# A change to a kernel

A Trainium2 kernel in Tile for eight cores. Each change is traced through the code before it is run; then its result is given, and at the end why.

## The inputs

From the reference program:

~~~python
kernel_name = 'mk_xattn_seq_d1_seqx_r4_1e631f'
~~~

The reference program's inputs, by name, type and shape, before any split over the cores:

~~~text
x: bfloat16 [32, 256, 256]
ctx_768: bfloat16 [32, 256, 192]
L0_xattn_ln1_g: bfloat16 [256]
L0_xattn_ln1_b: bfloat16 [256]
L0_xattn_ln2_g: bfloat16 [256]
L0_xattn_ln2_b: bfloat16 [256]
L0_xattn_ln3_g: bfloat16 [256]
L0_xattn_ln3_b: bfloat16 [256]
L0_xattn_sa_wq: bfloat16 [256, 1024]
L0_xattn_sa_wk: bfloat16 [256, 1024]
L0_xattn_sa_wv: bfloat16 [256, 1024]
L0_xattn_sa_wo: bfloat16 [1024, 256]
L0_xattn_sa_bo: bfloat16 [256]
L0_xattn_ca_wq: bfloat16 [256, 1024]
L0_xattn_ca_wk: bfloat16 [192, 1024]
L0_xattn_ca_wv: bfloat16 [192, 1024]
L0_xattn_ca_wo: bfloat16 [1024, 256]
L0_xattn_ca_bo: bfloat16 [256]
L0_xattn_ff_w1: bfloat16 [256, 2048]
L0_xattn_ff_b1: bfloat16 [2048]
L0_xattn_ff_w2: bfloat16 [1024, 256]
L0_xattn_ff_b2: bfloat16 [256]
~~~

## The kernel

This version passes the check below.

~~~python
import concourse.bass as bass
import concourse.tile as tile
from concourse import mybir
from concourse.masks import make_identity
BF = mybir.dt.bfloat16
F32 = mybir.dt.float32
ACTF = mybir.ActivationFunctionType
OP = mybir.AluOpType
ET = mybir.EngineType
NB = 4
LO, HI = 1e-20, 1e20
P = 128
GROUPS = [list(range(8))]
def input_shard_spec():
    s = (("core_a", "core_b", "hbm"), None, None)
    return {"x": s, "ctx_768": s}
def kernel(tc, ins, outs):
    nc = tc.nc
    I = {k.replace("L0_xattn_", ""): v for k, v in ins.items()}
    out = outs[0]
    V, A, T, G = nc.vector, nc.scalar, nc.tensor, nc.gpsimd
    out_v = out[:, :, :].rearrange("(r b) (p i) d -> b p r (i d)", b=NB, i=2)
    from contextlib import ExitStack
    with ExitStack() as es:
        const = es.enter_context(tc.sbuf_pool(name="const", bufs=1))
        work = es.enter_context(tc.sbuf_pool(name="work", bufs=2))
        ptp = es.enter_context(tc.sbuf_pool(name="ptp", bufs=4))
        keep = es.enter_context(tc.sbuf_pool(name="keep", bufs=NB))
        ps_s = es.enter_context(tc.psum_pool(name="ps_s", bufs=2))
        ps_o = es.enter_context(tc.psum_pool(name="ps_o", bufs=1))
        ps_m = es.enter_context(tc.psum_pool(name="ps_m", bufs=3))
        xin = const.tile([P, NB, 2, 256], BF, name="xin")
        cin = const.tile([P, NB, 2, 192], BF, name="cin")
        x_v = I["x"][:, :, :].rearrange("b (p i) d -> p b (i d)", i=2)
        c_v = I["ctx_768"][:, :, :].rearrange("b (p i) d -> p b (i d)", i=2)
        def load_x(a, z):
            nc.sync.dma_start(out=xin[:, a:z].rearrange("p b i d -> p b (i d)"), in_=x_v[:, a:z])
        def wload(name, kp, eng):
            w = I[name]
            K, N = w.shape
            t = const.tile([kp, K // kp, N], BF, name="w_" + name)
            eng.dma_start(out=t[:], in_=w[:, :].rearrange("(k p) n -> p k n", p=kp))
            return t
        def wload_ctx(name, eng):
            w = I[name]
            t = const.tile([P, 2, 1024], BF, name="w_" + name)
            eng.dma_start(out=t[:, 0, :], in_=w[0:128, :])
            eng.dma_start(out=t[0:64, 1, :], in_=w[128:192, :])
            return t
        vec1 = const.tile([4, P], BF, name="vec1")
        vec2 = const.tile([24, P], BF, name="vec2")
        def load_vec(dst, nm):
            A.dma_start(out=dst, in_=I[nm][:].rearrange("(k p) -> k p", p=P))
        load_x(0, 1)
        load_vec(vec1[0:2, :], "ln1_g")
        wq = wload("sa_wq", P, nc.sync)
        load_vec(vec1[2:4, :], "ln1_b")
        wk = wload("sa_wk", P, nc.sync)
        wv = wload("sa_wv", P, nc.sync)
        load_x(1, 4)
        nc.sync.dma_start(out=cin[:].rearrange("p b i d -> p b (i d)"), in_=c_v)
        bob = {}
        def load_bias(nm):
            t = const.tile([P, 256], BF, name="b_" + nm)
            A.dma_start(out=t[:], in_=I[nm][:].partition_broadcast(P))
            bob[nm] = t
        load_bias("sa_bo")
        cwk = wload_ctx("ca_wk", nc.sync)
        cwv = wload_ctx("ca_wv", nc.sync)
        wo = wload("sa_wo", P, nc.sync)
        load_vec(vec2[0:2, :], "ln2_g")
        load_vec(vec2[2:4, :], "ln2_b")
        cwq = wload("ca_wq", P, nc.sync)
        load_bias("ca_bo")
        cwo = wload("ca_wo", P, nc.sync)
        load_vec(vec2[4:6, :], "ln3_g")
        load_vec(vec2[6:8, :], "ln3_b")
        load_vec(vec2[8:24, :], "ff_b1")
        load_bias("ff_b2")
        w1 = wload("ff_w1", P, nc.sync)
        w2 = wload("ff_w2", P, nc.sync)
        ident = const.tile([P, P], BF, name="ident")
        make_identity(nc, ident[:])
        mhalf = const.tile([P, 2], F32, name="mhalf")
        G.memset(mhalf[:], -0.5)
        cols1 = const.tile([P, 4], F32, name="cols1")
        cols2 = const.tile([P, 24], F32, name="cols2")
        vaug = {}
        for w in ("s", "c"):
            for n in range(2):
                t = const.tile([P, 2, 16, 65], BF, name=f"vaug{w}{n}")
                vaug[w, n] = t
        cTt = []
        for n in range(2):
            t = const.tile([P, 2, 256], BF, name=f"cT{n}")
            cTt.append(t)
        rz = const.tile([P, 2, NB, 4, 2, 4], F32, name="rz")
        every = [const.tile([P, 8, 528 - 16 * b], BF, name=f"every{b}") for b in range(2)]
        flag = const.tile([1, 1], mybir.dt.int32, name="flag")
        red = const.tile([P, 2], F32, name="red")
        redb = const.tile([P, 1], BF, name="redb")
        tm = {}
        class St(dict):
            def __init__(self, b):
                self.b = b
            def __setitem__(self, k, v):
                tm[self.b, k] = clk.pe
                dict.__setitem__(self, k, v)
        def aged(b, key, dt):
            return lambda: (b, key) in tm and clk.pe - tm[b, key] >= dt
        S = [St(b) for b in range(NB)]
        def vec_cols(dst, src, n):
            pv = ps_m.tile([P, 24], BF, name="pm")
            T.transpose(pv[:, :n], src[:], ident[:n, :n])
            V.tensor_copy(dst[:], pv[:, :n])
        class Clock:
            def __init__(self):
                self.pe = self.a = self.v = 0.0
            def act(self, c):
                self.a = max(self.a, self.pe) + c
            def dve(self, c):
                self.v = max(self.v, self.pe) + c
            def mm(self, units):
                self.pe += units * 0.262
        clk = Clock()
        def ln_stats(x):
            st = work.tile([P, 2, 6], F32, name="st", bufs=4)
            mv = work.tile([P, 2, 2], F32, name="mv", bufs=4)
            for i in range(2):
                V.bn_stats(st[:, i, :], x[:, i, :])
            for i in range(2):
                V.bn_aggr(mv[:, i, :], st[:, i, :])
            clk.dve(1.0)
            rs = work.tile([P, 2], F32, name="rs", bufs=4)
            G.tensor_scalar_add(rs[:], mv[:, :, 1], 1e-5)
            G.tensor_tensor(rs[:], rs[:], mhalf[:], op=OP.pow)
            return x, mv, rs
        def ln_apply(x, mv, rs, name):
            clk.dve(0.66)
            xn = keep.tile([P, 2, 256], BF, name=name)
            for i in range(2):
                V.tensor_scalar(xn[:, i, :], x[:, i, :], mv[:, i, 0:1], rs[:, i : i + 1], op0=OP.subtract, op1=OP.mult)
            return xn
        def ln_T(xn, c, gi, tag):
            pt = ps_m.tile([P, 2, 256], BF, name="pm")
            for k in range(2):
                for i in range(2):
                    T.transpose(pt[:, k, i * P : (i + 1) * P], xn[:, i, k * P : (k + 1) * P], ident[:])
            clk.dve(0.65)
            hT = work.tile([P, 2, 256], BF, name="hT" + tag[:3])
            for k in range(2):
                V.tensor_scalar(hT[:, k, :], pt[:, k, :], c[:, gi + k : gi + k + 1], c[:, gi + 2 + k : gi + 3 + k], op0=OP.mult, op1=OP.add)
            return hT
        def evac(eng, o, i):
            fa = max(clk.a, clk.pe) + 0.478
            fv = max(clk.v, clk.pe) + 0.598
            if fa <= fv:
                clk.a = fa
                A.copy(o, i)
            else:
                clk.v = fv
                V.tensor_copy(o, i)
        def add_bias(x, bias, name, nb):
            t = keep.tile([P, 2, 256], F32, name=name, bufs=nb)
            for i in range(2):
                G.tensor_tensor(t[:, i, :], x[:, i, :], bias[:], op=OP.add)
            return t
        def c_projT(b, key, src, w, kp, c, eng):
            def f():
                hT = S[b][src]
                ps = ps_m.tile([P, 2, 256], F32, name="pm")
                for j in range(2):
                    m = 2 * c + j
                    for k in range(2):
                        T.matmul(ps[:, j, :], lhsT=w[:, k, m * P : (m + 1) * P], rhs=hT[:kp, k, :], start=k == 0, stop=k == 1)
                t = work.tile([P, 2, 256], BF, name=f"{key}{c}")
                evac(eng, t[:], ps[:])
                S[b][key, c] = t
            return (2, f, aged(b, src, 1.2))
        def c_projV(b, a, src, w, kp, i, n, eng):
            def f():
                hT = S[b][src]
                t = vaug[a, b % 2]
                ps = ps_m.tile([P, 8, 64], F32, name="pm")
                for k in range(2):
                    T.matmul(ps[:].rearrange("p a b -> p (a b)"), lhsT=hT[:kp, k, i * P : (i + 1) * P], rhs=w[:, k, n * 512 : (n + 1) * 512], start=k == 0, stop=k == 1)
                evac(eng, t[:, i, n * 8 : (n + 1) * 8, 0:64], ps[:])
            return (2, f, aged(b, src, 1.2))
        def c_ln1(b):
            def f():
                x = xin[:, b]
                S[b]["st1"] = ln_stats(x)
                if b:
                    S[b]["xb0"] = add_bias(x, bob["sa_bo"], "xb0", 4)
            return (0, f, lambda: True)
        def c_st(b, n):
            def f():
                S[b][f"st{n}"] = ln_stats(S[b][f"yst{n}"])
            return (0, f, aged(b, f"yst{n}", 0.3))
        def c_xn(b, n):
            def f():
                S[b][f"xn{n}"] = ln_apply(*S[b][f"st{n}"], f"xn{n}")
            return (0, f, aged(b, f"st{n}", 2.0))
        def c_lnT(b, src, dst, c, gi):
            def f():
                S[b][dst] = ln_T(S[b][src], c, gi, dst)
            return (1.2, f, aged(b, src, 1.2))
        def c_ctxT(b):
            def f():
                ptc = ps_m.tile([P, 2, 256], BF, name="pm")
                cT = cTt[b % 2]
                for k in range(2):
                    for i in range(2):
                        kp = P - 64 * k
                        T.transpose(ptc[:kp, k, i * P : (i + 1) * P], cin[:, b, i, k * P : k * P + kp], ident[:])
                V.tensor_copy(cT[:, 0, :], ptc[:, 0, :])
                V.tensor_copy(cT[:64, 1, :], ptc[:64, 1, :])
                clk.dve(0.5)
                S[b]["cT"] = cT
            return (1.2, f, lambda: True)
        def c_oT(a, b, g):
            def f():
                osb = S[b]["osb", a, g]
                pt = ps_m.tile([P, 2, 256], BF, name="pm")
                for m in range(2):
                    for i in range(2):
                        T.transpose(pt[:, m, i * P : (i + 1) * P], osb[:, i, m * P : (m + 1) * P], ident[:])
                t = work.tile([P, 2, 256], BF, name=f"oT{g}")
                V.tensor_copy(t[:], pt[:])
                clk.dve(0.331)
                S[b]["oT", a, g] = t
            return (1.0, f, lambda: True)
        ys = {}
        def ybuf(b):
            if b not in ys:
                ys[b] = work.tile([P, 528], BF, name="y")
            return ys[b]
        def check_z():
            t = work.tile([P, 2, 256], F32, name="x1")
            r = rz[:].rearrange("p a b g i h -> p (a b g i h)")
            V.tensor_scalar(t[:, 0, :], r, LO, None, op0=OP.is_ge)
            V.scalar_tensor_tensor(t[:, 1, :], r, HI, t[:, 0, :], op0=OP.is_le, op1=OP.mult, accum_out=red[:, 0:1])
            V.tensor_scalar(ybuf(2)[:, 512:528], red[:, 0:1].to_broadcast([P, 16]), 255.5, None, op0=OP.is_lt)
        def any_bad():
            V.tensor_reduce(red[:, 1:2], every[0][:, :, 512:528], axis=mybir.AxisListType.XY, op=OP.add)
            V.tensor_copy(redb[:], red[:, 1:2])
            pf = ps_m.tile([1, 1], F32, name="pm")
            T.matmul(pf[:], lhsT=redb[:], rhs=vaug["s", 0][:, 0, 0, 64:65], start=True, stop=True)
            V.tensor_scalar(flag[:], pf[:], 0.5, None, op0=OP.is_gt)
        def mm_out(b, lhs, w, res, name, dt):
            ps = ps_m.tile([P, 2, 256], F32, name="pm")
            for i in range(2):
                for m in range(8):
                    T.matmul(ps[:, i, :], lhsT=lhs(m)[:, i * P : (i + 1) * P], rhs=w[:, m, :], start=m == 0, stop=m == 7)
            clk.dve(0.602)
            y = work.tile([P, 2, 256], dt, name=name) if dt == F32 else ybuf(b)
            yv = y[:] if dt == F32 else y[:, 0:512].rearrange("p (i d) -> p i d", i=2)
            V.tensor_tensor(yv, ps[:], S[b][res][:], op=OP.add)
            return y
        ready_op = set()
        def c_oproj(a, b):
            def f():
                w, bias, res, xo, xbn = ((wo, "ca_bo", "xb0", "st2", "xb1"), (cwo, "ff_b2", "xb1", "st3", "xb2"))[a]
                x1 = mm_out(b, lambda m: S[b]["oT", a, m // 2][:, m % 2, :], w, res, f"x{a + 1}", F32)
                S[b]["y" + xo] = x1
                S[b][xbn] = add_bias(x1, bob[bias], xbn, 2 + a)
            return (8, f, lambda: (a, b) in ready_op)
        def c_ff1(b, m):
            def f():
                if m == 0:
                    S[b]["gT"] = [work.tile([P, 256], BF, name=f"gT{q}") for q in range(8)]
                hT = S[b]["hT3"]
                pg = ps_m.tile([P, 2, 256], F32, name="pm")
                for j, mm in enumerate((m + 8, m)):
                    for k in range(2):
                        T.matmul(pg[:, j, :], lhsT=w1[:, k, mm * P : (mm + 1) * P], rhs=hT[:, k, :], start=k == 0, stop=k == 1)
                clk.act(0.36)
                clk.dve(0.4)
                ge = ptp.tile([P, 256], BF, name="ge")
                A.activation(ge[:], pg[:, 0, :], ACTF.Gelu, bias=cols2[:, 8 + 8 + m : 9 + 8 + m])
                V.scalar_tensor_tensor(S[b]["gT"][m][:], pg[:, 1, :], cols2[:, 8 + m : 9 + m], ge[:], op0=OP.add, op1=OP.mult)
            return (2, f, lambda: True)
        def c_ff2(b):
            def f():
                y = mm_out(b, lambda m: S[b]["gT"][m], w2, "xb2", "y", BF)
                n = 528 if b == 2 else 512
                dst = every[b % 2][:] if n == 528 or b % 2 else every[0][:, :, 0:512]
                with tc.collective(replica_groups=GROUPS, shared_outs=[dst], sems=1) as cc:
                    (recv,) = cc.sems
                    inc = cc.remote_dma_broadcast_einops(dst, y[:, 0:n], remote_sem=recv, repeat="R p f -> S p R f")
                    cc.wait_inc(recv, inc, acquire=[dst])
                nc.sync.dma_start(out=out_v[b], in_=every[b % 2][:, :, 0:512])
            return (8, f, lambda: True)
        def scores(a, b, g):
            q, k = (("q", "k"), ("cq", "ck"))[a]
            qT, kT = S[b][q, g], S[b][k, g]
            pTs = []
            pss = []
            clk.mm(5)
            clk.act(1.85)
            for mm in range(2):
                ps = ps_s.tile([P, 2, 2, 256], F32, name="ps")
                for jt in range(2):
                    for h in range(2):
                        T.matmul(ps[:, h, jt, :], lhsT=kT[h * 64 : h * 64 + 64, mm, jt * P : (jt + 1) * P], rhs=qT[h * 64 : h * 64 + 64, mm, :], start=True, stop=True)
                pss.append(ps)
            for mm in range(2):
                pT = ptp.tile([P, 2, 2, 256], BF, name="pT")
                A.activation(pT[:], pss[mm][:], ACTF.Exp, scale=0.125)
                pTs.append(pT)
            return pTs
        def av(a, b, g, pTs, i):
            va = vaug["sc"[a], b % 2]
            if i == 0:
                S[b]["osb", a, g] = work.tile([P, 2, 256], BF, name="osb")
            osb = S[b]["osb", a, g]
            po = ps_o.tile([P, 4, 65], F32, name="po")
            for mm in range(2):
                for h in range(2):
                    for jt in range(2):
                        T.matmul(po[:, 2 * mm + h, :], lhsT=pTs[mm][:, h, jt, i * P : (i + 1) * P], rhs=va[:, jt, 4 * g + 2 * mm + h, :], start=jt == 0, stop=jt == 1)
            clk.mm(2)
            clk.dve(0.55)
            r = rz[:, a, b, g, i, :]
            V.reciprocal(r, po[:, :, 64])
            V.tensor_tensor(osb[:, i, :].rearrange("p (h d) -> p h d", d=64), po[:, :, 0:64], r.unsqueeze(2).to_broadcast([P, 4, 64]), op=OP.mult)
        def attn_safe(a, b, g):
            q, k = (("q", "k"), ("cq", "ck"))[a]
            qT, kT, va = S[b][q, g], S[b][k, g], vaug["sc"[a], b % 2]
            osb = S[b]["osb", a, g] = work.tile([P, 2, 256], BF, name="osb")
            for i in range(2):
                ps = ps_s.tile([P, 2, 2, 256], F32, name="ps")
                for mm in range(2):
                    for h in range(2):
                        T.matmul(ps[:, h, mm, :], lhsT=qT[h * 64 : h * 64 + 64, mm, i * P : (i + 1) * P], rhs=kT[h * 64 : h * 64 + 64, mm, :], start=True, stop=True)
                mx = work.tile([P, 2, 2], F32, name="st", bufs=4)
                V.tensor_reduce(mx[:], ps[:], axis=mybir.AxisListType.X, op=OP.max)
                V.tensor_scalar_mul(mx[:], mx[:], -0.125)
                pr = ptp.tile([P, 2, 2, 256], BF, name="pT")
                for mm in range(2):
                    for h in range(2):
                        A.activation(pr[:, h, mm, :], ps[:, h, mm, :], ACTF.Exp, bias=mx[:, h, mm : mm + 1], scale=0.125)
                pt = ps_m.tile([P, 8, P], BF, name="pm")
                for n in range(8):
                    h, mm, jt = n // 4, n // 2 % 2, n % 2
                    T.transpose(pt[:, n, :], pr[:, h, mm, jt * P : (jt + 1) * P], ident[:])
                pT = ptp.tile([P, 8, P], BF, name="pT")
                V.tensor_copy(pT[:], pt[:])
                po = ps_o.tile([P, 4, 65], F32, name="po")
                for n in range(8):
                    h, mm, jt = n // 4, n // 2 % 2, n % 2
                    T.matmul(po[:, 2 * mm + h, :], lhsT=pT[:, n, :], rhs=va[:, jt, 4 * g + 2 * mm + h, :], start=jt == 0, stop=jt == 1)
                r = rz[:, a, b, g, i, :]
                V.reciprocal(r, po[:, :, 64])
                V.tensor_tensor(osb[:, i, :].rearrange("p (h d) -> p h d", d=64), po[:, :, 0:64], r.unsqueeze(2).to_broadcast([P, 4, 64]), op=OP.mult)
        def run(l):
            for c, f, _ in l:
                f()
                clk.mm(c)
        todo = []
        def add(release, deadline, chunk):
            todo.append((deadline, len(todo), release, chunk))
        phases = [(0, 0), (0, 1), (1, 0), (0, 2), (1, 1), (0, 3), (1, 2), (1, 3)]
        at = {p: 4 * n for n, p in enumerate(phases)}
        for b in range(NB):
            t = at[0, b]
            old = at[0, b - 2] if b > 1 else -9
            if b:
                add(0, max(t - 5, 1), c_ln1(b))
                add(0, t - 3, c_xn(b, 1))
                add(0, t - 2, c_lnT(b, "xn1", "hT1", cols1, 0))
            for c in range(4):
                if b or c:
                    add(old + c, t + c - 0.5, c_projT(b, "q", "hT1", wq, P, c, "v"))
                    add(old + c, t + c - 0.5, c_projT(b, "k", "hT1", wk, P, c, "a"))
            for n in range(2):
                for i in range(2):
                    add(old + 5, t + 2 * n + 0.9, c_projV(b, "s", "hT1", wv, P, i, n, "a"))
            ro = t + 5
            t = at[1, b]
            old = at[1, b - 2] if b > 1 else -9
            d0 = max(t - 4, ro + 1)
            add(old + 4, t - 4.5, c_ctxT(b))
            add(ro, d0, c_oproj(0, b))
            add(ro, d0 + 0.5, c_st(b, 2))
            add(ro, min(d0 + 1, t - 1), c_xn(b, 2))
            add(ro, min(d0 + 1.5, t - 1), c_lnT(b, "xn2", "hT2", cols2, 0))
            for c in range(4):
                add(old + c, t + c - 1, c_projT(b, "ck", "cT", cwk, P, c, "a"))
                add(old + c, t + c - 0.5, c_projT(b, "cq", "hT2", cwq, P, c, "a"))
            for n in range(2):
                for i in range(2):
                    add(old + 5, t + 2 * n + 0.5, c_projV(b, "c", "cT", cwv, P, i, n, "a"))
            if b < 3:
                ro = t + 5
                d0 = min(t + 9, 25) if b < 2 else 30
                add(ro, d0, c_oproj(1, b))
                add(ro, d0 + 0.5, c_st(b, 3))
                add(ro, d0 + 1, c_xn(b, 3))
                add(30 if b == 2 else ro, d0 + 1.5, c_lnT(b, "xn3", f"hT3_{b}", cols2, 4))
        todo.sort(key=lambda x: x[:2])
        left = [sum(x[3][0] for x in todo) - 9.2]
        def pop(cyc, quota, force):
            spent = 0
            nz = 0
            while todo and (spent < quota or force):
                n = None
                for j, (d, _, rl, (c, f, r)) in enumerate(todo):
                    if force and d > cyc + 1.01:
                        break
                    if (c == 0 and nz) or rl > cyc:
                        continue
                    if r():
                        n = j
                        break
                if n is None:
                    if not force or todo[0][0] > cyc + 1.01:
                        break
                    n = 0
                d, _, rl, (c, f, r) = todo.pop(n)
                f()
                nz = c == 0
                clk.mm(c)
                left[0] -= c
                spent += c
            return spent
        with tc.manual_schedule(engines={ET.PE, ET.Activation, ET.DVE, ET.Pool}):
            S[0]["st1"] = ln_stats(xin[:, 0])
            vec_cols(cols1, vec1, 4)
            run([c_xn(0, 1), c_lnT(0, "xn1", "hT1", cols1, 0)])
            for t in vaug.values():
                G.memset(t[:, :, :, 64:65], 1.0)
            for t in [cwk, cwv] + cTt:
                G.memset(t[64:128, 1, :], 0.0)
            run([c_projT(0, "q", "hT1", wq, P, 0, "v"), c_projT(0, "k", "hT1", wk, P, 0, "a")])
            pend = None
            late = None
            for cyc in range(32):
                a, b = phases[cyc // 4]
                g = cyc % 4
                pT = scores(a, b, g)
                isl = {28: 0, 30: 1}.get(cyc)
                budget = left[0] / max(28 - cyc, 1)
                sp = 0
                if pend is not None:
                    pa, pb, pg, ppT = pend
                    av(pa, pb, pg, ppT, 0)
                    if late is not None:
                        run([c_oT(*late)])
                        if late[2] == 3:
                            ready_op.add(late[:2])
                    sp += pop(cyc, budget / 2, False)
                    av(pa, pb, pg, ppT, 1)
                    late = (pa, pb, pg)
                else:
                    vec_cols(cols2, vec2, 24)
                    S[0]["xb0"] = add_bias(xin[:, 0], bob["sa_bo"], "xb0", 4)
                if isl is not None:
                    S[isl]["hT3"] = S[isl][f"hT3_{isl}"]
                    run([c_ff1(isl, m) for m in range(8)])
                elif cyc in (29, 31):
                    run([c_ff2(cyc // 2 - 14)])
                else:
                    pop(cyc, budget - sp, False)
                pop(cyc, 0, True)
                pend = (a, b, g, pT)
            assert not todo, todo
            pa, pb, pg, ppT = pend
            S[2]["hT3"] = S[2]["hT3_2"]
            av(pa, pb, pg, ppT, 0)
            run([c_oT(*late)])
            run([c_ff1(2, 0)])
            av(pa, pb, pg, ppT, 1)
            run([c_ff1(2, m) for m in range(1, 3)])
            run([c_oT(pa, pb, pg)])
            run([c_ff1(2, 3)])
            run([c_oproj(1, 3)])
            check_z()
            run([c_ff1(2, 4), c_st(3, 3)])
            run([c_ff1(2, m) for m in range(5, 8)])
            run([c_ff2(2), c_xn(3, 3)])
            run([c_lnT(3, "xn3", "hT3", cols2, 4)])
            run([c_ff1(3, m) for m in range(8)])
            run([c_ff2(3)])
            any_bad()
        ys.clear()
        bad = nc.values_load(flag[0:1, 0:1], min_val=0, max_val=1)
        with tc.If(bad > 0):
            for b in range(NB):
                S[b] = St(b)
                run([c_ln1(b)])
                if not b:
                    S[0]["xb0"] = add_bias(xin[:, 0], bob["sa_bo"], "xb0", 4)
                run([c_xn(b, 1), c_lnT(b, "xn1", "hT1", cols1, 0)])
                for c in range(4):
                    run([c_projT(b, "q", "hT1", wq, P, c, "v"), c_projT(b, "k", "hT1", wk, P, c, "a")])
                run([c_projV(b, "s", "hT1", wv, P, i, n, "a") for n in range(2) for i in range(2)])
                run([c_ctxT(b)])
                run([c_projT(b, "ck", "cT", cwk, P, c, "a") for c in range(4)])
                run([c_projV(b, "c", "cT", cwv, P, i, n, "a") for n in range(2) for i in range(2)])
                for a in range(2):
                    if a:
                        run([c_st(b, 2), c_xn(b, 2), c_lnT(b, "xn2", "hT2", cols2, 0)])
                        run([c_projT(b, "cq", "hT2", cwq, P, c, "a") for c in range(4)])
                    for g in range(4):
                        attn_safe(a, b, g)
                        run([c_oT(a, b, g)])
                    run([c_oproj(a, b)])
                run([c_st(b, 3), c_xn(b, 3), c_lnT(b, "xn3", "hT3", cols2, 4)])
                run([c_ff1(b, m) for m in range(8)])
                if b == 2:
                    G.memset(ybuf(2)[:, 512:528], 0.0)
                run([c_ff2(b)])
~~~

## The check

Each version is built for the chip and then run in the instruction-level simulator with its race detector on. The run must end, and the outputs must be finite and agree with the reference within bounds. A version can fail by a data race, a semaphore race, a deadlock, NaN or inf, wrong values, a read of memory that it has not written, or a refusal by the build. The simulator fills memory that was never written with NaN and refuses most reads of bytes that still belong to an earlier tile. Tile gives a tile its slot at its first write; tiles of one tag take their slots in the order in which the code first writes them, while other ready work may be reordered; a deadlock over slots is found when the kernel is built.

## Change 1, to the kernel above

~~~diff
--- before.py
+++ after.py
@@ -95,7 +95,7 @@
             t = const.tile([P, 2, 256], BF, name=f"cT{n}")
             cTt.append(t)
         rz = const.tile([P, 2, NB, 4, 2, 4], F32, name="rz")
-        every = [const.tile([P, 8, 528 - 16 * b], BF, name=f"every{b}") for b in range(2)]
+        every = [const.tile([P, 8, 512 + 16 * b], BF, name=f"every{b}") for b in range(2)]
         flag = const.tile([1, 1], mybir.dt.int32, name="flag")
         red = const.tile([P, 2], F32, name="red")
         redb = const.tile([P, 1], BF, name="redb")
@@ -240,9 +240,9 @@
             r = rz[:].rearrange("p a b g i h -> p (a b g i h)")
             V.tensor_scalar(t[:, 0, :], r, LO, None, op0=OP.is_ge)
             V.scalar_tensor_tensor(t[:, 1, :], r, HI, t[:, 0, :], op0=OP.is_le, op1=OP.mult, accum_out=red[:, 0:1])
-            V.tensor_scalar(ybuf(2)[:, 512:528], red[:, 0:1].to_broadcast([P, 16]), 255.5, None, op0=OP.is_lt)
+            V.tensor_scalar(ybuf(1)[:, 512:528], red[:, 0:1].to_broadcast([P, 16]), 255.5, None, op0=OP.is_lt)
         def any_bad():
-            V.tensor_reduce(red[:, 1:2], every[0][:, :, 512:528], axis=mybir.AxisListType.XY, op=OP.add)
+            V.tensor_reduce(red[:, 1:2], every[1][:, :, 512:528], axis=mybir.AxisListType.XY, op=OP.add)
             V.tensor_copy(redb[:], red[:, 1:2])
             pf = ps_m.tile([1, 1], F32, name="pm")
             T.matmul(pf[:], lhsT=redb[:], rhs=vaug["s", 0][:, 0, 0, 64:65], start=True, stop=True)
@@ -263,7 +263,7 @@
                 w, bias, res, xo, xbn = ((wo, "ca_bo", "xb0", "st2", "xb1"), (cwo, "ff_b2", "xb1", "st3", "xb2"))[a]
                 x1 = mm_out(b, lambda m: S[b]["oT", a, m // 2][:, m % 2, :], w, res, f"x{a + 1}", F32)
                 S[b]["y" + xo] = x1
-                S[b][xbn] = add_bias(x1, bob[bias], xbn, 2 + a)
+                S[b][xbn] = add_bias(x1, bob[bias], xbn, 2 + 2 * a)
             return (8, f, lambda: (a, b) in ready_op)
         def c_ff1(b, m):
             def f():
@@ -283,8 +283,8 @@
         def c_ff2(b):
             def f():
                 y = mm_out(b, lambda m: S[b]["gT"][m], w2, "xb2", "y", BF)
-                n = 528 if b == 2 else 512
-                dst = every[b % 2][:] if n == 528 or b % 2 else every[0][:, :, 0:512]
+                n = 528 if b == 1 else 512
+                dst = every[b % 2][:, :, 0:n]
                 with tc.collective(replica_groups=GROUPS, shared_outs=[dst], sems=1) as cc:
                     (recv,) = cc.sems
                     inc = cc.remote_dma_broadcast_einops(dst, y[:, 0:n], remote_sem=recv, repeat="R p f -> S p R f")
@@ -393,13 +393,14 @@
                     add(old + 5, t + 2 * n + 0.5, c_projV(b, "c", "cT", cwv, P, i, n, "a"))
             if b < 3:
                 ro = t + 5
-                d0 = min(t + 9, 25) if b < 2 else 30
+                d0 = (18, 25, 31)[b]
                 add(ro, d0, c_oproj(1, b))
                 add(ro, d0 + 0.5, c_st(b, 3))
                 add(ro, d0 + 1, c_xn(b, 3))
-                add(30 if b == 2 else ro, d0 + 1.5, c_lnT(b, "xn3", f"hT3_{b}", cols2, 4))
+                if b < 2:
+                    add(ro, d0 + 1.5, c_lnT(b, "xn3", f"hT3_{b}", cols2, 4))
         todo.sort(key=lambda x: x[:2])
-        left = [sum(x[3][0] for x in todo) - 9.2]
+        left = [sum(x[3][0] for x in todo)]
         def pop(cyc, quota, force):
             spent = 0
             nz = 0
@@ -439,8 +440,7 @@
                 a, b = phases[cyc // 4]
                 g = cyc % 4
                 pT = scores(a, b, g)
-                isl = {28: 0, 30: 1}.get(cyc)
-                budget = left[0] / max(28 - cyc, 1)
+                budget = left[0] / (32 - cyc)
                 sp = 0
                 if pend is not None:
                     pa, pb, pg, ppT = pend
@@ -455,34 +455,34 @@
                 else:
                     vec_cols(cols2, vec2, 24)
                     S[0]["xb0"] = add_bias(xin[:, 0], bob["sa_bo"], "xb0", 4)
-                if isl is not None:
-                    S[isl]["hT3"] = S[isl][f"hT3_{isl}"]
-                    run([c_ff1(isl, m) for m in range(8)])
-                elif cyc in (29, 31):
-                    run([c_ff2(cyc // 2 - 14)])
-                else:
-                    pop(cyc, budget - sp, False)
+                pop(cyc, budget - sp, False)
                 pop(cyc, 0, True)
                 pend = (a, b, g, pT)
-            assert not todo, todo
+            while todo:
+                run([todo.pop(0)[3]])
             pa, pb, pg, ppT = pend
-            S[2]["hT3"] = S[2]["hT3_2"]
+            for b in range(3):
+                S[b]["hT3"] = S[b].get(f"hT3_{b}")
             av(pa, pb, pg, ppT, 0)
             run([c_oT(*late)])
-            run([c_ff1(2, 0)])
+            run([c_ff1(0, m) for m in range(3)])
             av(pa, pb, pg, ppT, 1)
-            run([c_ff1(2, m) for m in range(1, 3)])
+            run([c_ff1(0, m) for m in range(3, 6)])
             run([c_oT(pa, pb, pg)])
-            run([c_ff1(2, 3)])
+            run([c_ff1(0, m) for m in range(6, 8)])
             run([c_oproj(1, 3)])
             check_z()
-            run([c_ff1(2, 4), c_st(3, 3)])
-            run([c_ff1(2, m) for m in range(5, 8)])
-            run([c_ff2(2), c_xn(3, 3)])
+            run([c_ff1(1, 0), c_st(3, 3)])
+            run([c_lnT(2, "xn3", "hT3", cols2, 4)])
+            run([c_ff1(1, m) for m in range(1, 8)])
+            run([c_ff2(0), c_xn(3, 3)])
             run([c_lnT(3, "xn3", "hT3", cols2, 4)])
+            run([c_ff1(2, m) for m in range(8)])
+            run([c_ff2(1)])
             run([c_ff1(3, m) for m in range(8)])
+            run([c_ff2(2)])
+            any_bad()
             run([c_ff2(3)])
-            any_bad()
         ys.clear()
         bad = nc.values_load(flag[0:1, 0:1], min_val=0, max_val=1)
         with tc.If(bad > 0):
@@ -508,6 +508,6 @@
                     run([c_oproj(a, b)])
                 run([c_st(b, 3), c_xn(b, 3), c_lnT(b, "xn3", "hT3", cols2, 4)])
                 run([c_ff1(b, m) for m in range(8)])
-                if b == 2:
-                    G.memset(ybuf(2)[:, 512:528], 0.0)
+                if b == 1:
+                    G.memset(ybuf(1)[:, 512:528], 0.0)
                 run([c_ff2(b)])
~~~

### Trace

1. The hunks in order.
   - `every[b]` becomes 512 and 528 columns for b = 0 and 1, the reverse of before.
   - `check_z` writes `ybuf(1)[:, 512:528]`, and `any_bad` reads `every[1][:, :, 512:528]`.
   - Tag `xb2` gets 4 slots instead of 3; `xb1` keeps 2.
   - `c_ff2` sends 528 columns for b == 1, with `dst = every[b % 2][:, :, 0:n]`.
   - `oproj(1,b)` deadlines become 18, 25 and 31, and `lnT(2, xn3)` leaves `todo`.
   - `left` and `budget` spread the work over 32 cycles, and the feed-forward work leaves the loop.
   - The tail becomes ff1(0), oproj(1,3), check_z, ff1(1), ff2(0), ff1(2), ff2(1), ff1(3), ff2(2), any_bad, ff2(3).
   - The fallback zeroes the flag columns for b == 1.

2. Shapes. For b=0 and b=2, n=512 and `every[0]` has exactly 512 columns. For b=1, n=528 and `every[1]` has 528. For b=3, n=512, a strided part of it. The source `y[:, 0:n]` comes from a [P, 528] tile. No access leaves its tile.

3. Are all sent bytes of y(1) written? `check_z` fills 512:528 and `mm_out` fills 0:512 through `ybuf(1)`, the same tile. y(0), y(2) and y(3) send only 0:512, so their unwritten tails are never read. In the fallback, `ys.clear()` makes new tiles, and `G.memset(ybuf(1)[:, 512:528], 0.0)` precedes `c_ff2(1)`. Covered in both paths.

4. Tag `y`, two slots. First writes run y(1) in `check_z`, y(0) in ff2(0), y(2), y(3). y(2) comes after both ff2(0) and ff2(1), so each older tile already has its last reader. y(3) again waits only on earlier sends. Is there a cycle through peers? Send 0 needs the peers' `every[0]`, and send 1 their `every[1]`, both fresh. Sends 2 and 3 need output DMAs 0 and 1. Every edge points backwards.

5. Tag `gT{q}`, two slots. ff1(0) and ff1(1) fill both. ff2(0) precedes ff1(2), and ff2(1) precedes ff1(3). No third generation is opened before the oldest one is consumed.

6. Tag `hThT3`, two slots, since `tag[:3]` merges `hT3_0`, `hT3_1` and `hT3`. The loop makes the tiles for b=0 and b=1. The third is `c_lnT(2, "xn3", "hT3", ...)`, after ff1(0,7), the last read of b=0. The fourth is `c_lnT(3, ...)`, after ff1(1,7). `S[2].get("hT3_2")` gives None, but `c_lnT(2)` stores the real tile before `c_ff1(2, m)` reads it. This closes as well.

7. Residuals. All four `xb2` tiles exist before ff2(0), since oproj(1,3) runs earlier; three slots would block on DVE's later read, while `2 + 2 * a` = 4 holds them. For `xb1`, generation b=2 comes from oproj(0,2), release 17 and deadline 20. oproj(1,0) has deadline 18 and has been ready since cycle 13, so the sorted pick takes it first. Generation b=3 (release 25) needs oproj(1,1), deadline 25, forced at cycle 24. Order holds.

8. Tag `oT{g}`, two slots. Phase (1,0)'s tiles block those of (1,1), whose g=0 transpose is emitted at cycle 18. oproj(1,0) with deadline 18 is forced in cycle 17, because 18 ≤ 17 + 1.01. This is the tightest moved deadline, and it fits by one cycle. For (1,1), the reuse is at cycle 26 and the force at 24. (1,2) has no successor two phases on. `osb` alternates between two slots as scores and `c_oT` proceed.

9. The loop's last trips. (1,2,3) is transposed at cycle 29 and `ready_op` gains (1,2) there, equal to its release 29. At cycle 30 the force reaches 31 ≤ 31.01, and at cycle 31 it reaches xn(2,3) with 32 ≤ 32.01. The `while todo` drain keeps deadline order for any remainder. `budget` divides by 1 at cycle 31, never by zero. The b=3 `cq`, `ck` and V chunks have deadlines up to 30.5 and are forced before their scores and AV.

10. Could `mv` and `rs` (4 slots) hold a fifth unread generation under the new budget? Total work is 54.4 + 3·59.6 + 26.4 = 259.6 units, about 8.1 a cycle. Fixed attention work adds about 10 units, so the clock moves more than 2.0 each cycle and `c_xn` is ready one cycle later, with an early deadline. `nz` stops adjacent zero-cost chunks. Three `c_ln1` plus one `c_st` together would still be four. In the tail, only st(3,3) is open. Not every pick was run by hand, but no overflow shows.

11. `x2` tiles: oproj(1,2) needs x2(0), last read by xn(0,3), deadline 19; oproj(1,3) needs x2(1), deadline 26. The `x1` tile in `check_z` comes after all `x1` readers. `rz` is complete there, because av(1,3,3) with i=1 precedes it.

12. `any_bad` before ff2(3): its reduce reads columns 512:528 received in collective 1, after `cc.wait_inc(recv, inc, acquire=[dst])`, with `dst` covering all 528. Can a peer's broadcast 3 overwrite them? It lands in 0:512 of each row, which are disjoint bytes. The output DMA of b=1 reads 0:512 and precedes the readiness of collective 3 through `shared_outs`. The PE matmul waiting on this reduce needs only the peers' broadcast 1, which depends on nothing later. All cores sum the same received flags, so they take the same branch. Fallback broadcast 1 rewrites the full tile after the flag was loaded.

13. Space. The `every` total is unchanged, and `xb2` adds 2048 bytes. const is about 91,100, work 67,900, ptp 10,240 and keep 32,768: about 202,000 against about 212,800 bytes, roughly 11 KB free. PSUM stays at 4 + 1 + 3 = 8 banks. New operands use the same engines, memories and dtypes as before.

14. Weighing. No slot cycle, unwritten byte or shape fault turned up. The riskiest new access is the `every[1][:, :, 512:528]` read next to collective 3; `dst = every[b % 2][:, :, 0:n]` with n=512 closes it. What risk remains lies in unseen collective tracking of that strided part, and in the pick order of the new budget. The forecast is a pass.

Verdict before the run: it passes the check (chance of passing: 86 in 100).

### Result

The version passed the check.

## Why change 1 passed

A near version deadlocked:

~~~text
concourse.bass_interp.DeadlockException: Deadlock detected!
Tile xb1_1550 (needed by I-1551, InstTensorTensor from kernel.py::166) is waiting for a slot of tag 'xb1' (without tag= or offset=, a tile's tag is its name) of pool 'keep' (bufs=2); all of that tag's slots are held by xb1_622, xb1_971.
If the tiles on a line above must be live at the same time, raise bufs= for their tag or give some of them another tag.
Core 0, ins I-1552, InstTensorTensor from kernel.py::166 deadlocked waiting for instruction I-1551, InstTensorTensor from kernel.py::166 to start in instruction I-1552
[cut]
~~~

From that version to this one:

~~~diff
--- before.py
+++ after.py
@@ -394,5 +394,5 @@
             if b < 3:
                 ro = t + 5
-                d0 = 31 if b < 2 else 32
+                d0 = (18, 25, 31)[b]
                 add(ro, d0, c_oproj(1, b))
                 add(ro, d0 + 0.5, c_st(b, 3))
~~~

The easiest break is tag `xb1`, since `keep.tile(..., name=name, bufs=nb)` still gives it `2 + 2 * a` = 2 slots for a = 0. `c_oproj(0, b)` opens generation b, and only `mm_out` in `c_oproj(1, b)` reads it last, as `S[b][res]`. The rule comes from the code and the message: under `manual_schedule` the third generation finds a slot if it is written after `oproj(1,0)` has been issued.

`d0 = (18, 25, 31)[b]` ensures that. `oproj(0,2)` has release 17 and deadline 20, while `oproj(1,0)` has release 13 and deadline 18. `oproj(0,3)` has release 25 and deadline 26, against 25 for `oproj(1,1)`, which is forced at cycle 24.

The near version's `d0 = 31 if b < 2 else 32` sorted `oproj(1,0)` behind `oproj(0,2)`. The message matches: `xb1_1550` waits while `xb1_622` and `xb1_971` hold both slots, likely the tiles of b = 0 and 1. Their releasing reads stood later in the fixed order. The build found the cycle, so that version gave no program for a chip.

The same table also serves the `oT` tags: `oproj(1,0)` is forced in cycle 17, before cycle 18 reopens `oT0`. The printed part of the message does not name that tag.

The trace in hindsight. The forecast was right. Step 7 decided it: deadline 18 before 20 for the third `xb1` tile, and 25 before 26 for the fourth; step 8 adds the `oT` margin of one cycle. Step 10 says too much of `nz`: each call of `pop` resets it, and a forced pick through `n = 0` passes over it, so two zero-cost chunks can still follow each other. The recount agrees on 259.6 units, about 202,000 bytes and 8 banks. Step 12 rested on builder tracking that is not printed, for `shared_outs` and the output DMA of b = 1. Step 10 did not run every pick by hand. The pass settles both doubts for the checker; it does not settle the first for the chip.

To carry over. When a change moves the deadlines of a hand-ordered schedule, check for each tag with N slots that the last reader of generation n is issued before the first write of generation n + N.
